# A change to a kernel

A Trainium2 kernel in raw Bass. Each change is traced through the code before it is run; then its result is given, and at the end why.

## The inputs

The reference program's inputs, by name, type and shape:

~~~text
x: float32 [64, 128, 160]
ctx_2048: float32 [64, 77, 256]
fside_S_0: float32 [128]
L0_xattn_a1_wq: float32 [160, 1280]
L0_xattn_a1_wk: float32 [160, 1280]
L0_xattn_a1_wv: float32 [160, 1280]
L0_xattn_a1_wo: float32 [1280, 160]
L0_xattn_a1_bo: float32 [160]
L0_xattn_a2_wq: float32 [160, 1280]
L0_xattn_a2_wk: float32 [256, 1280]
L0_xattn_a2_wv: float32 [256, 1280]
L0_xattn_a2_wo: float32 [1280, 160]
L0_xattn_a2_bo: float32 [160]
L0_xattn_ff_w1: float32 [160, 1280]
L0_xattn_ff_b1: float32 [1280]
L0_xattn_ff_w2: float32 [640, 160]
L0_xattn_ff_b2: float32 [160]
L0_xattn_ln1_g: float32 [160]
L0_xattn_ln1_b: float32 [160]
L0_xattn_ln2_g: float32 [160]
L0_xattn_ln2_b: float32 [160]
L0_xattn_ln3_g: float32 [160]
L0_xattn_ln3_b: float32 [160]
L1_xattn_W_q: float32 [160, 160]
L1_xattn_W_k: float32 [256, 160]
L1_xattn_W_v: float32 [256, 160]
L1_xattn_W_k_ip: float32 [256, 160]
L1_xattn_W_v_ip: float32 [256, 160]
L1_xattn_W_out: float32 [160, 160]
L1_xattn_b_out: float32 [160]
~~~

## The kernel

This version passes the check below. Parts that the changes do not touch are left out, as marked.

~~~python
import concourse.bass as bass
from concourse import mybir
from contextlib import ExitStack
def xattn_program(nc: bass.Bass, D, out: bass.AP):
    fp32 = mybir.dt.float32
    f32r = mybir.dt.float32r
    ALU = mybir.AluOpType
    ACT = mybir.ActivationFunctionType
    AX = mybir.AxisListType.X
    x_dram, ctx_dram = D["x"], D["ctx_2048"]
    B, N, C = x_dram.shape
    T, E = ctx_dram.shape[1:]
    H, DH = 20, 64
    INNER = H * DH
    FF = 4 * C
    GB = 4
    GROUPS = B // GB
    NP = H // 2
    HB = GB // 2
    HT = HB * 128
    U0 = NP * 2
    M = C - 128
    NIP = 4
    TT = T - NIP
# ... lines 25 to 29 left out
    RING = {"q": 3, "kc": 2, "vc": 2}
# ... lines 31 to 34 left out
    F = FF // 128
    STEP = 60
    L1_SLOT = [6, 7, 9, 10, 11, 13, 14, 15, 17, 18, 22, 26, 27, 29, 33, 37, 41, 45, 49, 53]
    LAST_L1_SLOT = list(range(4, 14)) + list(range(20, 30))
    L0_SLOT = [s for s in range(STEP) if s not in L1_SLOT]
    NORM_SLOT = {(0, 0): -12, (0, 1): -2, (1, 0): 25, (1, 1): 40, (2, 0): 52, (2, 1): 65, (3, 0): 60, (3, 1): 71}
# ... lines 41 to 48 stand in the diff
    CTX1_SLOT = {0: 59, 1: 65, 2: 82, 3: 89}
    LAST_CTX1_SLOT = {0: 58, 1: 65, 2: 80, 3: 85}
    ctx = ExitStack()
    with ctx:
        def sb(name, shape, dt=fp32):
            return ctx.enter_context(nc.sbuf_tensor(name, shape, dt))
# ... lines 55 to 57 left out
        q_slice = sb("q_slice", [128, RING["q"], 3, 128], f32r)
        q_split = nc.dram_tensor("q_split", [2, NP, 128, 3, 128], fp32, kind="Internal").ap()
        w_k0 = split_weights("w_k0", INNER)
        w_v0 = split_weights("w_v0", INNER)
        kc_slice = sb("kc_slice", [128, RING["kc"], 2, 2, 128], f32r)
        kc_split = nc.dram_tensor("kc_split", [NP, 128, 2, 2, 128], fp32, kind="Internal").ap()
        vc_slice = sb("vc_slice", [128, RING["vc"], 2, 2, 256], f32r)
# ... lines 65 to 76 stand in the diff
        ln_g = sb("ln_g", [128, 3, C])
        ln_b = sb("ln_b", [128, 3, C])
        bias = sb("bias", [128, 4, C])
        b_1 = sb("b_1", [128, 2 * FF // 128])
# ... lines 81 to 88 left out
        xres = sb("xres", [128, 3, HB, C])
# ... lines 90 to 101 left out
        qk = sb("qk", [128, 2, 3, HT])
        v_sb = sb("v_sb", [128, 2, HB, 4, DH])
        kx = [sb("kx0", [128, 2, 2, HB * T]), sb("kx1", [128, NP, 2, HB * T])]
        SE = sb("SE", [128, 4, 512])
# ... lines 106 to 110 left out
        later = sb("later", [128, 3, INNER])
# ... lines 112 to 118 left out
        q1st_full = sb("q1st", [128, 2 * W1 * HT], f32r)
# ... lines 120 to 139 left out
        PT = ctx.enter_context(nc.psum_tensor("PT", [128, 512], fp32))
# ... lines 141 to 185 stand in the diff
        PLAIN.append((w_2[:, :, :], D["L0_xattn_ff_w2"].rearrange("(p k) n -> k p n", k=128)))
        for w, t in (("L1_xattn_W_k_ip", w_kip), ("L1_xattn_W_v_ip", w_vip)):
            PLAIN.append((t[:, :, :], D[w].rearrange("(c k) n -> k c n", k=128)))
        PLAIN.append((w_out[:, :], D["L1_xattn_W_out"][0:128, :]))
        PLAIN.append((w_rest[96:128, :], D["L1_xattn_W_out"][128:C, :]))
        for k in range(3):
            EARLY.append((ln_g[:, k, :], D[f"L0_xattn_ln{k + 1}_g"].partition_broadcast(128)))
            EARLY.append((ln_b[:, k, :], D[f"L0_xattn_ln{k + 1}_b"].partition_broadcast(128)))
        for k, w in enumerate(("L0_xattn_a1_bo", "L0_xattn_a2_bo", "L0_xattn_ff_b2", "L1_xattn_b_out")):
            EARLY.append((bias[:, k, :], D[w].partition_broadcast(128)))
        EARLY.append((b_1[:, :], D["L0_xattn_ff_b1"].rearrange("(t p) -> p t", p=128)))
        EARLY.append((fside[:, :], D["fside_S_0"].rearrange("(p a) -> p a", a=1)))
# ... lines 198 to 241 stand in the diff
                steps = [0]
                def done(ins):
                    steps[0] += 1
                    ins.then_inc(setup_pool, 1)
                    pool.wait_ge(setup_pool, steps[0])
# ... lines 247 to 268 left out
                done(g.affine_select(out=own_head, in_=own_head, compare_op=ALU.is_ge, fill=0.0,
                                     base=NIP - 1, pattern=[[NIP, H], [0, D1]], channel_multiplier=-1))
                pk = pick[:, :, :].rearrange("p b (h n) -> p b h n", n=NIP)
                done(g.memset(pick[:, :, :], 0.0))
# ... lines 273 to 284 stand in the diff
                 "qk_done", "kc_done", "v_done",
# ... lines 286 to 289 left out
                 "qq_done", "n20_done", "d_chain", "tail_part", "sip_done", "sipe_done", "mask_done",
# ... lines 291 to 297 stand in the diff
                  ("vc", lambda name: name[0] == "v" and 2 * name[2] >= U0)]
        def l1_slots(g):
            return L1_SLOT if g < GROUPS - 1 else LAST_L1_SLOT
        UNIT_AT = {}
        for g in range(GROUPS):
# ... lines 303 to 313 left out
        FIRST, LAST = -STEP // 4, STEP * GROUPS + STEP
# ... lines 315 to 319 left out
        def slots(at):
            table = {}
            for t, what in at:
                table.setdefault(t, []).append(what)
            return lambda t: table.get(t, [])
        products_at = slots((product_slot(UNIT_AT[t]), UNIT_AT[t]) for t in sorted(UNIT_AT))
        outputs_at = slots((product_slot(UNIT_AT[t]) + OUT_LAG - PV_LAG, UNIT_AT[t]) for t in sorted(UNIT_AT))
        NORMS = sorted((STEP * g + s, g, k, h) for g in range(GROUPS) for (k, h), s in NORM_SLOT.items())
        NORM = {x[1:]: i for i, x in enumerate(NORMS)}
        REAL_NORM = {x[1:]: i for i, x in enumerate([y for y in NORMS if y[2] < 3])}
        norms_at = slots((x[0], x[1:]) for x in NORMS)
        preps_at = slots((STEP * g + PREP_SLOT[h], (g, h)) for g in range(GROUPS) for h in range(2))
# ... lines 332 to 340 stand in the diff
                           for g in range(GROUPS) for h in range(2) for w in range(W1)]
                          + [(STEP * g + K1_SLOT[1] + 1 + w, ("k1", g, 1, w)) for g in range(GROUPS) for w in range(W1)])
        late_at = slots(
            [(t, ("v", u[1], u[2] // 2)) for t, u in UNIT_AT.items() if u[0] == "l0" and u[2] % 2 == 0]
# ... lines 345 to 354 left out
        def qk_at(t):
            if l0_at(t + 2) is None:
                return []
            g, n = l0_at(t + 2)[1:]
            return [("qk", g, n)] + ([("kc", g, n - U0)] if U0 <= n < U0 + NP else [])
        JOBS = [j for t in range(FIRST, LAST) for j in qk_at(t) + late_at(t)]
        JOB = {name: n for n, name in enumerate(JOBS)}
        NTH, seen = {}, {}
        for name in JOBS:
            NTH[name] = seen[name[0]] = seen.get(name[0], 0) + 1
        SLICE = {}
        for name in JOBS:
            for kind, own in SLICED:
# ... lines 368 to 378 stand in the diff
                        "ctx1": "gv_done", "ipT": "ipT_done", "ip": "o1_done", "oT1": "o1T_done", "y": "y_done"}
            return S[freed_by[name[0]]], NTH[name]
        def bank(name):
            return PG[JOB[name] % len(PG)]
# ... lines 383 to 394 left out
        with nc.Block() as block:
# ... lines 396 to 400 left out
            def _(sp):
                def load_context(g, h):
                    if h == 0 and g >= 1:
                        sp.wait_ge(S["h_done"], NTH[("ff", g - 1, 2 * F - 1)])
                    elif h == 1:
                        sp.wait_ge(S["job_full"], JOB[("cT", g, 0)] + 1)
# ... lines 407 to 409 left out
                def store(g, b):
                    sp.wait_ge(S["y_done"], GB * g + b + 1)
                    sp.dma_start(out[GB * g + b], x1[:, b, :]).then_inc(S[f"out_done{b // HB}"], 16)
                def load_x(g, h):
                    g0, h0 = divmod(2 * g + h - 3, 2)
                    if g0 >= 0:
                        sp.wait_ge(S["down_added"], NTH[("down", g0, h0)])
                    sp.dma_start(x_of(g, h), x_dram[GB * g + HB * h:GB * g + HB * h + HB].rearrange("b n c -> n b c"))\
                        .then_inc(S[f"x_in{(2 * g + h) % 3}"], 16)
                def load_slice(kind, i):
# ... lines 420 to 452 stand in the diff
                        if kind == "q1":
                            sp.wait_ge(S["q1_done"], 2 * g + h + 1)
                            if g > 0:
                                sp.wait_ge(S["s_done"], PLACE[("l1", g - 1, W1 * (HB * h + HB) - 1)] + 1)
                            for k, src in enumerate((q1_hi, q1_lo, q1_hi)):
                                sp.dma_start(q1st[32 * k:32 * k + 32, h, w, :].bitcast(fp32), src[row:row + 32, r, :].bitcast(fp32))\
                                    .then_inc(S[f"q1_in{h}{w}"], 16)
                        else:
                            sp.wait_ge(S["k1_done"], 2 * g + 2)
                            if g > 0:
                                sp.wait_ge(S["kbd_done"], GB * W1 * g)
# ... lines 464 to 473 left out
                for h in range(2):
                    sp.wait_ge(S[f"out_done{h}"], 16 * HB * GROUPS)
            @block.tensor
            def _(pe):
# ... lines 478 to 497 left out
                def ctx_rows(ps, w, c0, n, b, rows):
                    for c in range(2):
                        for i, (hw, hc) in enumerate(SPLIT3):
                            last = mm(ps, cT[:, c, hc, TS * b:TS * b + rows], w[:, c, hw, c0:c0 + n],
                                      start=(c == 0 and i == 0), stop=(c == 1 and i == 2))
                    return last
# ... lines 504 to 510 stand in the diff
                    pe.wait_ge(S["nT_dve"], NORM[(g, k, h)] + 1)
                def job(name):
                    kind, g, i = name[0], name[1], name[-1]
                    if JOB[name] >= len(PG):
# ... lines 515 to 521 stand in the diff
                            for b in range(HB):
                                last = tr(ps[:, TS * (HB * c + b):TS * (HB * c + b + 1)],
                                          cin[:, b, 128 * c:128 * c + 128], ident[0:TS, 0:TS])
                    elif kind == "xT":
# ... lines 526 to 530 left out
                    elif kind == "qk":
# ... lines 532 to 537 stand in the diff
                            last = rows160(ps[:, HT:2 * HT], w_k0, 128 * p, h)
                    elif kind == "kc":
# ... lines 540 to 543 left out
                        last = ctx_cols(ps[:, 0:GB * TS], kc_slice[:, s, :, :, :], 0, 0, GB * TS)
                    elif kind == "v":
# ... lines 546 to 551 stand in the diff
                                last = rows160_out(o, w_v0, 128 * p, 256, h, b)
                            else:
                                last = ctx_rows(o, vc_slice[:, s, :, :, :], 0, 256, HB * h + b, T)
                    elif kind == "ff":
                        h, t = i // F, i % F
# ... lines 557 to 560 left out
                    elif kind == "down":
                        pe.wait_ge(S["h_done"], NTH[("ff", g, F * i + F - 1)])
# ... lines 563 to 604 left out
                    last.then_inc(S["job_full"], 1)
                def wo(g, n):
                    m, p = NL0 * g + n, n % NP
# ... lines 608 to 614 stand in the diff
                    for b in range(HB):
                        last = mm(PW[:, C * b:C * b + C], OTs[:, n % 2, 128 * b:128 * b + 128], w_o[n // U0][:, p, :],
                                  start=(p == 0 and b == 0), stop=(p == NP - 1), skip_group_check=True)
                    last.then_inc(S["wo_done"], 1)
                def scores(u):
# ... lines 620 to 626 left out
                    if layer == "l0":
# ... lines 628 to 630 left out
                        if n >= U0:
                            pe.wait_ge(S["kc_done"], NP * g + p + 1)
# ... lines 633 to 701 left out
            def _(act):
                a_ = nc.scalar.activation
                def take(name):
                    act.wait_ge(S["job_full"], JOB[name] + 1)
                    return bank(name)
                def job(name):
                    kind, g, i = name[0], name[1], name[-1]
                    if kind == "cT":
                        w = HB * TS
                        a_(cT[:, :, 0, w * i:w * i + w], take(name)[:, 0:2 * w].rearrange("p (c n) -> p c n", c=2),
                           ACT.Copy).then_inc(S["cT_act"], 1)
# ... lines 713 to 715 left out
                    elif kind == "qk":
                        ps = take(name)
                        last = a_(qk[:, i % 2, 0, :], ps[:, 0:HT], ACT.Copy, scale=SCALE0)
                        if i < U0:
                            for e in range(2):
                                last = a_(qk[DH * e:DH * e + DH, i % 2, 1 + e, :], ps[DH * e:DH * e + DH, HT:2 * HT],
                                          ACT.Copy)
# ... lines 723 to 728 stand in the diff
                                last = a_(kx[h][rows, i if h else i % 2, e, :].rearrange("p (b t) -> p b t", t=T),
                                          ps[rows, HB * TS * h:HB * TS * h + HB * TS].rearrange("p (b t) -> p b t", t=TS)[:, :, 0:T],
                                          ACT.Copy)
# ... lines 732 to 746 left out
                    elif kind == "k1":
# ... lines 748 to 752 left out
                        a_(k1_hi[:, r, :, TT:T], ps[:, GB * TS:GB * TS + GB * NIP].rearrange("p (b t) -> p b t", t=NIP),
                           ACT.Copy).then_inc(S["k1_hi"], 1)
# ... lines 755 to 761 left out
                    elif kind == "ipT":
                        a_(ipTs[:, :], take(name)[0:H * NIP, 0:128], ACT.Copy).then_inc(S["ipT_done"], 1)
                    elif kind == "oT1":
                        a_(o1T[:, :], take(name)[:, 0:256], ACT.Copy).then_inc(S["o1T_done"], 1)
                def ot_out(u):
# ... lines 767 to 771 left out
                    a_(OTs[:, n % 2, :], PVS[place % len(PVS)][:, 0:HT], ACT.Copy).then_inc(S["ots_done"], 1)
                def pt_out(u):
# ... lines 774 to 778 left out
                    a_(PTs[0:J, place % 3, :], PT[0:J, :], ACT.Copy).then_inc(S["pts_done"], 1)
# ... lines 780 to 794 left out
                def context_squares(g, h):
# ... lines 796 to 798 left out
                    for b in range(HB):
# ... lines 800 to 812 stand in the diff
                            ot_out(u)
                    if t in UNIT_AT:
                        exp(UNIT_AT[t])
                    for name in qk_at(t):
# ... lines 817 to 819 left out
                    for g, b, part in tails_at(t):
                        if part == 3:
                            act.wait_ge(S["sip_done"], GB * g + b + 1)
                            e = sip[:, b % 2, :, :]
                            a_(e, e, ACT.Exp).then_inc(S["sipe_done"], 1)
                    for g, h in preps_at(t):
# ... lines 826 to 833 stand in the diff
                chain = [0]
# ... lines 835 to 838 left out
                def take(name):
                    dve.wait_ge(S["job_full"], JOB[name] + 1)
# ... lines 841 to 847 stand in the diff
                    for b in range(HB):
# ... lines 849 to 886 left out
                def job(name):
# ... lines 888 to 899 left out
                    elif kind == "xT":
# ... lines 901 to 903 left out
                        v.tensor_tensor(nT[64:128, n, 1, :], ps[64:128, HT:2 * HT], nT[64:128, n, 1, :].bitcast(fp32),
                                        ALU.subtract).then_inc(S["nT_dve"], 1)
# ... lines 906 to 922 left out
                    elif kind == "k1":
# ... lines 924 to 927 left out
                        v.tensor_tensor(k1_lo[:, r, :, TT:T],
                                        ps[:, GB * TS:GB * TS + GB * NIP].rearrange("p (b t) -> p b t", t=NIP),
                                        k1_hi[:, r, :, TT:T].bitcast(fp32), ALU.subtract).then_inc(S["k1_done"], 1)
                    elif kind == "q1":
                        ps = take(name)
                        dve.wait_ge(S["q1_hi"], 2 * g + i + 1)
                        v.scalar_tensor_tensor(q1_lo[:, :, :].rearrange("p r n -> p (r n)"), ps[:, :], SCALE1,
                                               q1_hi[:, :, :].rearrange("p r n -> p (r n)").bitcast(fp32),
                                               ALU.mult, ALU.subtract).then_inc(S["q1_done"], 1)
# ... lines 937 to 955 left out
                def block_out(g, n):
                    dve.wait_ge(S["wo_done"], NL0 * g + n + 1)
                    dve.wait_ge(S["bias_added"], NORM[(g, n // U0, n // NP % 2)] + 1)
# ... lines 959 to 961 left out
                def softmax_in(u):
# ... lines 963 to 967 left out
                    if layer == "l1":
                        b, w = n // W1, n % W1
                        if w == 0 and GB * g + b >= 2:
                            dve.wait_ge(S["job_full"], JOB[("ipT",) + divmod(GB * g + b - 2, GB)] + 1)
# ... lines 972 to 982 left out
                def unit_out(u):
# ... lines 984 to 998 left out
                    gp = SE[:, place % 4, 0:4 * TT].rearrange("p (i j) -> p i j", j=TT)
                    v.tensor_tensor(gp, o[:, :, D1:D1 + TT], gp, ALU.mult).then_inc(S["on_done"], 1)
                    dve.wait_ge(S["on_done"], j)
                    v.tensor_reduce(qq[:, b % 2, 4 * w:4 * w + 4], gp, AX, ALU.add).then_inc(S["qq_done"], 1)
                def image_scores(g, b, part):
# ... lines 1004 to 1015 left out
                    else:
                        dve.wait_ge(S["tail_part"], 4 * j + 2)
                        v.tensor_reduce(r20[:, 1, :], e, AX, ALU.max).then_inc(S["tail_part"], 1)
# ... lines 1019 to 1035 stand in the diff
                        dve.wait_ge(S["sipe_done"], j + 1)
                        then(v.tensor_reduce(r20[:, 2, :], e, AX, ALU.add))
# ... lines 1038 to 1043 left out
                for t in range(FIRST, LAST):
# ... lines 1045 to 1066 left out
                    for g, b, part in tails_at(t):
                        if 0 <= part < 3:
# ... lines 1069 to 1076 stand in the diff
                own = [0]
                def then(ins):
# ... lines 1079 to 1081 left out
                def rstd_of(g, k, h):
                    pool.wait_ge(S["ln_stats"], REAL_NORM[(g, k, h)] + 1)
                    then(gp.tensor_scalar(vp[:, :].unsqueeze(2), mv[:, :, 1:2], EPS_LN, None, ALU.add))
                    gp.tensor_tensor(rstd[:, :], vp[:, :], p_mhalf[:, 0:HB], ALU.pow).then_inc(S["rstd_done"], 1)
# ... lines 1086 to 1108 left out
                def own_keys(g, k):
# ... lines 1110 to 1112 left out
                    if j > 3:
                        pool.wait_ge(S["s_done"], PLACE[("l1",) + divmod(j - 4, GB * W1)] + 1)
# ... lines 1115 to 1121 stand in the diff
                        normalise(UNIT_AT[t])
                    for g, k, h in norms_at(t - 1):
# ... lines 1124 to 1129 left out
                    for g, h in preps_at(t):
                        pool.wait_ge(S["c_sq"], HB * (2 * g + h + 1))
                        gp.tensor_tensor(cst[:, 1, :], cst[:, 0, :], p_half[0:TS, 0:HB], ALU.pow).then_inc(S["c_pow"], 1)
# ... lines 1133 to 1156 left out
~~~

## The check

Each version is built for the chip and then run in the instruction-level simulator with its race detector on. The run must end, and the outputs must be finite and agree with the reference within bounds. A version can fail by a data race, a semaphore race, a deadlock, NaN or inf, wrong values, a read of memory that it has not written, or a refusal by the build. The simulator fills memory that was never written with NaN and refuses most reads of bytes that still belong to an earlier tile.

## Change 1, to the kernel above

~~~diff
--- before.py
+++ after.py
@@ -41,8 +41,12 @@
     FF_SLOT = [56, 56, 56, 56, 56, 68, 68, 68, 68, 68]
     Q1_SLOT = [62, 73]
     PREP_SLOT = [23, 30]
-    LATER_SLOT, PLAIN_SLOT, SPLIT_LAG, COPY_LAG = 0, -2, 2, 3
-    SLICE_SLOT = {"kc": 14, "vc": 14}
+    SPLIT_SLOT = [-12, -12, -2, -1, 20, 21, 23, 24, 24, 24, 24, 25]
+    SPLIT_LOAD = [None, None, None, None, 1, 2, 3, 4, 4, 4, 4, 18]
+    RAW_LOAD = {"kc": 22, "vc": 26}
+    KEYS_ZERO = 27
+    LEAD = {"q": 2, "kc": 1, "vc": 1}
+    PLAIN_SLOT = 48
     VIP_SLOT = 58
     K1_SLOT = (52, 58)
     PT_LAG, PV_LAG, OUT_LAG = 1, 2, 3
@@ -65,12 +69,11 @@
         vc_split = nc.dram_tensor("vc_split", [NP // 2, 128, 2, 2, 256], fp32, kind="Internal").ap()
         w_o = [sb("w_o0", [128, NP, C]), sb("w_o1", [128, NP, C])]
         w_1 = split_weights("w_1", 2 * FF)
-        w_2 = sb("w_2", [128, FF // 128, C])
+        plain = sb("plain", [128, F + 4, C])
+        w_2, w_kip, w_vip = plain[:, 0:F, :], plain[:, F:F + 2, :], plain[:, F + 2:F + 4, :]
         w_q1 = split_weights("w_q1h", C)
         w_k1 = sb("w_k1h", [128, 2, 2, C], f32r)
         w_v1 = sb("w_v1h", [128, 2, 2, C], f32r)
-        w_kip = sb("w_kip", [128, 2, C])
-        w_vip = sb("w_vip", [128, 2, C])
         w_out = sb("w_out", [128, C])
         w_rest = sb("w_rest", [128, C])
         small = sb("small", [128, C])
@@ -141,45 +144,42 @@
         PVS = [ctx.enter_context(nc.psum_tensor(f"PV{i}", [128, 512], fp32)) for i in range(2)]
         def sem(name):
             return ctx.enter_context(nc.semaphore(name))
-        stage_in = [sem(f"stage_in{i}") for i in range(4)]
         wo_in = sem("wo_in")
-        low_used = sem("low_used")
-        stage_used = sem("stage_used")
         plain_in = sem("plain_in")
-        hi_done = sem("hi_done")
         setup_pool = sem("setup_pool")
+        early_in = sem("early_in")
+        x_first = sem("x_first")
+        raw_in = {k: sem(f"raw_{k}") for k in ("q", "kc", "vc")}
+        split_in = [sem(f"split_in{i}") for i in range(12)]
         copied = sem("copied")
-        early_in = sem("early_in")
-        TEMP = [q1st_full[:, 0:INNER], q1st_full[:, INNER:2 * INNER],
-                vc_slice[:, :, :, :, :].rearrange("p i c h n -> p (i c h n)")[:, 0:INNER]]
-        def copied_to(split, term, n):
-            return split.rearrange("p k n -> k p n"), term.rearrange("k (p n) -> k p n", n=n)
+        keys_zero = sem("keys_zero")
+        plain_row = plain[:, :, :].rearrange("p k n -> p (k n)")
+        keys_row = kx[1][:, :, :, :].rearrange("p a e n -> p (a e n)")
+        terms = [q1st_full[:, 0:INNER], q1st_full[:, INNER:2 * INNER],
+                 vc_slice[:, :, :, :, :].rearrange("p i c h n -> p (i c h n)")[:, 0:INNER]]
         def rest_of(w):
             return [(w[128:C, :], M * r, M * r + M) for r in range(4)]
-        def q_parts(a):
-            w, q = D[f"L0_xattn_a{a + 1}_wq"], q_split[a]
-            return [([(w[0:128, :], 0, 128)], TEMP[0], TEMP[1], INNER,
-                     [copied_to(q[:, :, 0, :], TEMP[0], 128), copied_to(q[:, :, 1, :], TEMP[1], 128)]),
-                    (rest_of(w), TEMP[2 - 2 * a], None, INNER, [copied_to(q[:, :, 2, :], TEMP[2 - 2 * a], 128)])]
-        def own_parts(name, tiles):
+        def own_parts(name, tiles, raw, rem_raw):
             w = D[name]
-            n = w.shape[1]
-            return [([(w[0:128, :], 0, 128)], tiles[0][:, :], tiles[1][:, :], n, []),
-                    (rest_of(w), tiles[2][:, :], None, n, [])]
-        def context_parts(name, split, n):
-            w = D[name]
-            return [([(w[128 * c:128 * c + 128, :], 0, 128)], TEMP[0], TEMP[1], INNER,
-                     [copied_to(split[:, :, c, 0, :], TEMP[0], n), copied_to(split[:, :, c, 1, :], TEMP[1], n)])
-                    for c in range(2)]
-        q0 = q_parts(0)
-        SPLITS = q0[0:1] + own_parts("L0_xattn_a1_wk", w_k0) + q0[1:2] + own_parts("L0_xattn_a1_wv", w_v0)
-        RESTS = [i for i, x in enumerate(SPLITS) if x[2] is None]
-        LATER = context_parts("L0_xattn_a2_wk", kc_split, 128) + q_parts(1) + context_parts("L0_xattn_a2_wv", vc_split, 256)
-        LATER += own_parts("L0_xattn_ff_w1", w_1) + own_parts("L1_xattn_W_q", w_q1)
-        for name, tile in (("L1_xattn_W_k", w_k1), ("L1_xattn_W_v", w_v1)):
-            for c in range(2):
-                LATER.append(([(D[name][128 * c:128 * c + 128, :], 0, 128)], tile[:, c, 0, :], tile[:, c, 1, :], C, []))
-        stage = [SE[:, 0:3, :].rearrange("p a b -> p (a b)")] + [later[:, i, :] for i in range(3)]
+            return [([(w[0:128, :], 0, 128)], tiles[0][:, :], tiles[1][:, :], raw, []),
+                    (rest_of(w), tiles[2][:, :], None, rem_raw, [])]
+        def context_part(name, tile, raw):
+            return ([(D[name].rearrange("(c k) n -> k c n", k=128), 0, 128)], tile[:, :, 0, :], tile[:, :, 1, :],
+                    raw.rearrange("p (c n) -> p c n", c=2), [])
+        def copied_to(j):
+            return q_split[1, :, :, j, :].rearrange("p k n -> k p n"), terms[j].rearrange("k (p n) -> k p n", n=128)
+        SPLITS = (own_parts("L0_xattn_a1_wk", w_k0, SE[:, 0:3, :].rearrange("p a b -> p (a b)")[:, 0:INNER], plain_row[:, 0:INNER])
+                  + own_parts("L0_xattn_a1_wv", w_v0, later[:, 0, :], later[:, 1, :])
+                  + own_parts("L0_xattn_ff_w1", w_1, later[:, 0, :], later[:, 1, :]))
+        q1_parts = own_parts("L0_xattn_a2_wq", terms, later[:, 2, :], keys_row[:, 0:INNER])
+        SPLITS.append(q1_parts[0][0:4] + ([copied_to(0), copied_to(1)],))
+        SPLITS += own_parts("L1_xattn_W_q", w_q1, plain_row[:, 0:C], plain_row[:, C:2 * C])
+        SPLITS.append(context_part("L1_xattn_W_k", w_k1, plain_row[:, 2 * C:4 * C]))
+        SPLITS.append(context_part("L1_xattn_W_v", w_v1, plain_row[:, 4 * C:6 * C]))
+        SPLITS.append(q1_parts[1][0:4] + ([copied_to(2)],))
+        q_raw = keys_row[:, 0:2 * INNER].rearrange("p (j n) -> p j n", j=2)
+        kc_raw = [later[:, 0, :], later[:, 1, :]]
+        vc_raw = [later[:, 2, :], plain_row[:, 0:INNER]]
         EARLY, PLAIN = [], []
         for a, w in enumerate(("L0_xattn_a1_wo", "L0_xattn_a2_wo")):
             PLAIN.append((w_o[a][:, :, :], D[w].rearrange("(p k) n -> k p n", k=128)))
@@ -198,44 +198,25 @@
         with nc.Block() as block:
             @block.sync
             def _(sp):
-                def load(i):
+                sp.dma_start(xres[:, 0, :, :], x_dram[0:HB].rearrange("b n c -> n b c")).then_inc(x_first, 16)
+                for i in range(2):
                     for src, p0, p1 in SPLITS[i][0]:
-                        sp.dma_start(stage[i % 4][p0:p1, 0:INNER], src).then_inc(stage_in[i % 4], 16)
-                for i in range(4):
-                    load(i)
-                for dst, src in EARLY:
-                    sp.dma_start(dst, src, allow_slow_non_contiguous=True).then_inc(early_in, 16)
-                for i in range(len(SPLITS)):
-                    sp.wait_ge(stage_used, i + 1)
-                    if i in RESTS:
-                        sp.wait_ge(low_used, RESTS.index(i) + 1)
-                    if i + 4 < len(SPLITS):
-                        load(i + 4)
-                    for dst, src in SPLITS[i][4]:
-                        sp.dma_start(dst, src.bitcast(fp32)).then_inc(copied, 16)
-                sp.wait_ge(early_in, 16 * len(EARLY))
-                sp.wait_ge(copied, 16 * sum(len(x[4]) for x in SPLITS))
+                        sp.dma_start(SPLITS[i][3][p0:p1], src).then_inc(split_in[i], 16)
+                w = D["L0_xattn_a1_wq"]
+                sp.dma_start(q_raw[:, 0, :], w[0:128, :]).then_inc(raw_in["q"], 16)
+                for src, p0, p1 in rest_of(w):
+                    sp.dma_start(q_raw[p0:p1, 1, :], src).then_inc(raw_in["q"], 16)
+                for i in range(2, 4):
+                    for src, p0, p1 in SPLITS[i][0]:
+                        sp.dma_start(SPLITS[i][3][p0:p1], src).then_inc(split_in[i], 16)
             @block.scalar
             def _(act):
-                count = [0, 0, 0, 0]
-                for i, (parts, hi, lo, n, _) in enumerate(SPLITS):
-                    count[i % 4] += 16 * len(parts)
-                    act.wait_ge(stage_in[i % 4], count[i % 4])
-                    nc.scalar.activation(hi, stage[i % 4][:, 0:n], mybir.ActivationFunctionType.Copy)\
-                        .then_inc(hi_done, 1)
+                for dst, src in EARLY:
+                    act.dma_start(dst, src, allow_slow_non_contiguous=True).then_inc(early_in, 16)
             @block.vector
             def _(dve):
                 nc.vector.memset(gv[:, :, :, :], 1.0)
                 nc.vector.memset(qk[:, :, :, :], 0.0)
-                for i, (parts, hi, lo, n, _) in enumerate(SPLITS):
-                    s = stage[i % 4]
-                    dve.wait_ge(hi_done, i + 1)
-                    if lo is not None:
-                        nc.vector.tensor_tensor(lo, s[:, 0:n], hi.bitcast(fp32), ALU.subtract).then_inc(stage_used, 1)
-                    else:
-                        nc.vector.tensor_tensor(hi[M:2 * M], s[M:2 * M, 0:n], hi[M:2 * M].bitcast(fp32), ALU.subtract)\
-                            .then_inc(stage_used, 1)
-                dve.wait_ge(stage_used, len(SPLITS))
             @block.gpsimd
             def _(pool):
                 g = nc.gpsimd
@@ -273,12 +254,6 @@
                 done(g.affine_select(out=pk, in_=pk, compare_op=ALU.not_equal, fill=1.0, base=0,
                                      pattern=[[-NIP, GB], [0, H], [-1, NIP]], channel_multiplier=1))
                 done(g.memset(kx[0][:, :, :, :], 0.0))
-                done(g.memset(kx[1][:, :, :, :], 0.0))
-                for i in RESTS:
-                    hi, s, rows = SPLITS[i][1], stage[i % 4], slice(3 * M, 4 * M)
-                    pool.wait_ge(hi_done, i + 1)
-                    g.tensor_tensor(hi[rows], s[rows, 0:INNER], hi[rows].bitcast(fp32), ALU.subtract).then_inc(low_used, 1)
-                    pool.wait_ge(low_used, RESTS.index(i) + 1)
         names = ["x_in0", "x_in1", "x_in2", "c_in", "out_done0", "out_done1", "job_full",
                  "ln_stats", "ln_t", "rstd_done", "nx_done", "nT_act", "nT_dve", "bias_added",
                  "c_sq", "c_pow", "c_dve", "cT_act", "cT_dve",
@@ -291,7 +266,9 @@
                  "ipT_done", "o1_done", "o1T_done", "y_done", "pool_own"]
         names += [f"q1_in{h}{w}" for h in range(2) for w in range(W1)] + [f"k1_in{w}" for w in range(W1)]
         names += [f"{kind}_in{i}" for kind in RING for i in range(RING[kind])]
-        names += ["later_in0", "later_in1", "later_in2", "later_hi", "later_used", "later_copied"]
+        names += [f"{kind}_{what}" for kind in RING for what in ("high", "made")]
+        names += [f"{kind}_stored{i}" for kind in RING for i in range(RING[kind])]
+        names += ["split_high", "split_done"]
         S = {n: sem(n) for n in names}
         SLICED = [("q", lambda name: name[0] == "qk"),
                   ("kc", lambda name: name[0] == "kc"),
@@ -332,9 +309,10 @@
         tails_at = slots((tail_slot(g, b) + d, (g, b, d)) for g in range(GROUPS) for b in range(GB) for d in range(-1, 9))
         contexts_at = slots((max(FIRST, STEP * g + (PREP_SLOT[0] + 2 if h else FF_SLOT[-1] + 1 - STEP)), (g, h))
                             for g in range(GROUPS) for h in range(2))
-        later_at = slots((LATER_SLOT + 2 * i, i) for i in range(len(LATER)))
+        splits_at = slots((s, i) for i, s in enumerate(SPLIT_SLOT))
+        split_loads_at = slots((s, i) for i, s in enumerate(SPLIT_LOAD) if s is not None)
         xs_at = slots((max(FIRST, STEP * (g - 1) + (FF_SLOT[0] + 2 if h else FF_SLOT[F] + 2 - STEP)), (g, h))
-                      for g in range(GROUPS) for h in range(2))
+                      for g in range(GROUPS) for h in range(2) if g + h)
         def ctx1_slot(g, b):
             return STEP * g + (CTX1_SLOT if g < GROUPS - 1 else LAST_CTX1_SLOT)[b]
         stacks_at = slots([(STEP * g + Q1_SLOT[h] + 1 + w, ("q1", g, h, w))
@@ -368,11 +346,32 @@
                 if own(name):
                     SLICE[name] = (kind, sum(1 for x in SLICE.values() if x[0] == kind))
         NAME_OF = {x: name for name, x in SLICE.items()}
-        AFTER_COPIES = [("qk", 0, U0), ("kc", 0, 0), ("v", 0, U0 // 2)]
+        JOB_SLOT = {name: t for t in range(FIRST, LAST) for name in qk_at(t) + late_at(t)}
+        FIRST_USE = {}
+        for name in JOBS:
+            if name in SLICE and not (name[0] == "qk" and name[2] >= U0):
+                kind = SLICE[name][0]
+                what = {"q": (name[2] // U0, name[2] % NP), "kc": name[2], "vc": name[2] % (NP // 2)}[kind]
+                FIRST_USE.setdefault((kind, what), SLICE[name])
+        MADE = set(FIRST_USE.values())
         AFTER_SPLITS = next(name for name in JOBS if name[0] in ("ff", "q1", "k1", "ctx1"))
-        JOB_SLOT = {name: t for t in range(FIRST, LAST) for name in qk_at(t) + late_at(t)}
-        slices_at = slots((JOB_SLOT[NAME_OF[(kind, i - RING[kind])]] + 1 if i >= RING[kind] else
-                           SLICE_SLOT.get(kind, FIRST), (kind, i)) for kind, i in NAME_OF)
+        makes_at = slots((JOB_SLOT[NAME_OF[x]] - LEAD[x[0]], x) for x in sorted(MADE))
+        stores_at = slots((JOB_SLOT[NAME_OF[x]] - LEAD[x[0]] + 1, x) for x in sorted(MADE))
+        slices_at = slots((JOB_SLOT[NAME_OF[(kind, i - RING[kind])]] + 1, (kind, i))
+                          for kind, i in NAME_OF if (kind, i) not in MADE)
+        def made_up_to(kind, i):
+            return sum(1 for k, j in MADE if k == kind and j <= i)
+        def made_in_slot(kind, r, i):
+            return sum(1 for k, j in MADE if k == kind and j <= i and j % RING[kind] == r)
+        def slice_tile(kind, i):
+            r = i % RING[kind]
+            if kind == "q":
+                return q_slice[:, r, :, :]
+            return kc_slice[:, r, :, :, :] if kind == "kc" else vc_slice[:, r, :, :, :]
+        def slice_dram(kind, name):
+            if kind == "q":
+                return q_split[name[2] // U0, name[2] % NP]
+            return kc_split[name[2]] if kind == "kc" else vc_split[name[2] % (NP // 2)]
         def read_out(name):
             freed_by = {"xT": "nT_dve", "qk": "qk_done", "kc": "kc_done", "v": "v_done", "cT": "cT_dve", "ff": "h_done",
                         "down": "down_added", "q1": "q1_done", "k1": "k1_done", "vip": "vip_done",
@@ -420,33 +419,50 @@
                     n = RING[kind]
                     if i >= n:
                         sp.wait_ge(S["job_full"], JOB[NAME_OF[(kind, i - n)]] + 1)
-                    name = NAME_OF[(kind, i)]
-                    if name in AFTER_COPIES:
-                        sp.wait_ge(S["later_copied"], 16 * sum(len(x[4]) for x in LATER))
-                    if kind == "q":
-                        src, dst = q_split[name[2] // U0, name[2] % NP], q_slice[:, i % RING[kind], :, :]
-                    if kind == "kc":
-                        src, dst = kc_split[name[2]], kc_slice[:, i % RING[kind], :, :, :]
-                    if kind == "vc":
-                        src, dst = vc_split[name[2] % (NP // 2)], vc_slice[:, i % RING[kind], :, :, :]
-                    sp.dma_start(dst.bitcast(fp32), src).then_inc(S[f"{kind}_in{i % n}"], 16)
+                    if NAME_OF[(kind, i)] == ("qk", 0, U0):
+                        sp.wait_ge(copied, 16 * 3)
+                    if (kind, i - 1) in MADE:
+                        for r in range(n):
+                            sp.wait_ge(S[f"{kind}_stored{r}"], 16 * made_in_slot(kind, r, i))
+                    sp.dma_start(slice_tile(kind, i).bitcast(fp32), slice_dram(kind, NAME_OF[(kind, i)]))\
+                        .then_inc(S[f"{kind}_in{i % n}"], 16)
+                def store_slice(kind, i):
+                    sp.wait_ge(S[f"{kind}_made"], made_up_to(kind, i))
+                    sp.dma_start(slice_dram(kind, NAME_OF[(kind, i)]), slice_tile(kind, i).bitcast(fp32))\
+                        .then_inc(S[f"{kind}_stored{i % RING[kind]}"], 16)
+                def load_split(i):
+                    if i < len(SPLITS) - 1:
+                        sp.wait_ge(S["split_done"], 4)
+                    else:
+                        sp.wait_ge(S["q_made"], NP)
+                    for src, p0, p1 in SPLITS[i][0]:
+                        sp.dma_start(SPLITS[i][3][p0:p1], src).then_inc(split_in[i], 16)
+                def load_raw(kind):
+                    sp.wait_ge(S["split_done"], 6 if kind == "kc" else len(SPLITS) - 1)
+                    w = D["L0_xattn_a2_wk" if kind == "kc" else "L0_xattn_a2_wv"]
+                    for c, raw in enumerate(kc_raw if kind == "kc" else vc_raw):
+                        sp.dma_start(raw, w[128 * c:128 * c + 128, :]).then_inc(raw_in[kind], 16)
                 for t in range(FIRST, LAST):
-                    for i in later_at(t - COPY_LAG):
-                        if LATER[i][4]:
-                            sp.wait_ge(S["later_used"], i + 1)
-                        for dst, src in LATER[i][4]:
-                            sp.dma_start(dst, src.bitcast(fp32)).then_inc(S["later_copied"], 16)
-                    for i in later_at(t):
-                        if i >= 3:
-                            sp.wait_ge(S["later_used"], i - 2)
-                        for src, p0, p1 in LATER[i][0]:
-                            sp.dma_start(later[p0:p1, i % 3, 0:LATER[i][3]], src).then_inc(S[f"later_in{i % 3}"], 16)
+                    for kind, i in stores_at(t):
+                        store_slice(kind, i)
+                    for i in splits_at(t - 1):
+                        if SPLITS[i][4]:
+                            sp.wait_ge(S["split_done"], i + 1)
+                        for dst, src in SPLITS[i][4]:
+                            sp.dma_start(dst, src.bitcast(fp32)).then_inc(copied, 16)
                     for kind, i in slices_at(t):
                         load_slice(kind, i)
+                    if t in (FIRST, 6):
+                        w, src = PLAIN[0 if t == FIRST else 1]
+                        sp.dma_start(w, src, allow_slow_non_contiguous=True).then_inc(wo_in, 16)
+                    for i in split_loads_at(t):
+                        load_split(i)
+                    for kind, slot in RAW_LOAD.items():
+                        if t == slot:
+                            load_raw(kind)
                     if t == PLAIN_SLOT:
-                        sp.dma_start(PLAIN[0][0], PLAIN[0][1], allow_slow_non_contiguous=True).then_inc(wo_in, 16)
-                    if t == LATER_SLOT + 1:
-                        for dst, src in PLAIN[1:]:
+                        sp.wait_ge(S["vc_made"], NP // 2)
+                        for dst, src in PLAIN[2:]:
                             sp.dma_start(dst, src, allow_slow_non_contiguous=True).then_inc(plain_in, 16)
                     for kind, g, h, w in stacks_at(t):
                         r, row = (0, 32 * w) if w < 4 else (1, 96)
@@ -504,7 +520,10 @@
                 def slice_in(name):
                     kind, i = SLICE[name]
                     n = RING[kind]
-                    pe.wait_ge(S[f"{kind}_in{i % n}"], 16 * (i // n + 1))
+                    if (kind, i) in MADE:
+                        pe.wait_ge(S[f"{kind}_made"], made_up_to(kind, i))
+                    else:
+                        pe.wait_ge(S[f"{kind}_in{i % n}"], 16 * (i // n + 1 - made_in_slot(kind, i % n, i)))
                     return i % n
                 def wait_nT(g, k, h):
                     pe.wait_ge(S["nT_act"], NORM[(g, k, h)] + 1)
@@ -515,7 +534,8 @@
                         pe.wait_ge(*read_out(JOBS[JOB[name] - len(PG)]))
                     ps = bank(name)
                     if name == AFTER_SPLITS:
-                        pe.wait_ge(S["later_used"], len(LATER))
+                        pe.wait_ge(S["split_done"], len(SPLITS))
+                        pe.wait_ge(plain_in, 16 * (len(PLAIN) - 2))
                     if kind == "cT":
                         pe.wait_ge(S["c_dve"], HB * (2 * g + i + 1))
                         for c in range(2):
@@ -532,6 +552,8 @@
                         a, h, p = i // U0, i // NP % 2, i % NP
                         if p == 0:
                             wait_nT(g, a, h)
+                        if (g, i) == (0, 0):
+                            pe.wait_ge(S["split_done"], 2)
                         s = slice_in(name)
                         last = rows160(ps[:, 0:HT], [q_slice[:, s, j, :] for j in range(3)], 0, h)
                         if a == 0:
@@ -546,6 +568,8 @@
                         a, h, p = 2 * i // U0, 2 * i // NP % 2, 2 * i % NP
                         if a == 1:
                             s = slice_in(name)
+                        elif (g, i) == (0, 0):
+                            pe.wait_ge(S["split_done"], 4)
                         for b in range(HB):
                             o = ps[0:K0[a], 256 * b:256 * b + 256]
                             if a == 0:
@@ -608,7 +632,7 @@
                     if m == 0:
                         pe.wait_ge(wo_in, 16)
                     if m == U0:
-                        pe.wait_ge(plain_in, 16 * (len(PLAIN) - 1))
+                        pe.wait_ge(wo_in, 32)
                     pe.wait_ge(S["ots_done"], m + 1)
                     if p == 0 and m > 0:
                         pe.wait_ge(S["x_done"], block_of(g, n))
@@ -723,6 +747,8 @@
                         last.then_inc(S["qk_done"], 1)
                     elif kind == "kc":
                         ps = take(name)
+                        if (g, i) == (0, 0):
+                            act.wait_ge(keys_zero, 1)
                         for h in range(2):
                             for e in range(2):
                                 rows = slice(DH * e, DH * e + DH)
@@ -800,13 +826,28 @@
                         if g + h + b:
                             act.wait_ge(S["c_sq"], HB * (2 * g + h) + b)
                         a_(csq, cin[:, b, :], ACT.Square, accum_out=cst[:, 0, b:b + 1]).then_inc(S["c_sq"], 1)
-                def later_high(i):
-                    parts, hi, lo, n, copies = LATER[i]
-                    act.wait_ge(S[f"later_in{i % 3}"], 16 * sum(len(x[0]) for x in LATER[i % 3:i + 1:3]))
-                    before = sum(len(x[4]) for x in LATER[0:i])
-                    if copies and before:
-                        act.wait_ge(S["later_copied"], 16 * before)
-                    a_(hi, later[:, i % 3, 0:n], ACT.Copy).then_inc(S["later_hi"], 1)
+                def split_high(i):
+                    parts, hi, lo, raw, _ = SPLITS[i]
+                    act.wait_ge(split_in[i], 16 * len(parts))
+                    a_(hi, raw, ACT.Copy).then_inc(S["split_high"], 1)
+                def slice_high(kind, i):
+                    n, name, tile = RING[kind], NAME_OF[(kind, i)], slice_tile(kind, i)
+                    act.wait_ge(raw_in[kind], 16 * (5 if kind == "q" else 2))
+                    if kind == "vc" and i == 0:
+                        act.wait_ge(copied, 16 * 3)
+                    if i >= n:
+                        act.wait_ge(S["job_full"], JOB[NAME_OF[(kind, i - n)]] + 1)
+                        if made_in_slot(kind, i % n, i - 1):
+                            act.wait_ge(S[f"{kind}_stored{i % n}"], 16 * made_in_slot(kind, i % n, i - 1))
+                    if kind == "q":
+                        p = name[2] % NP
+                        a_(tile[:, 0:3:2, :], q_raw[:, :, 128 * p:128 * p + 128], ACT.Copy).then_inc(S["q_high"], 1)
+                    else:
+                        c0, w = (128 * name[2], 128) if kind == "kc" else (256 * (name[2] % (NP // 2)), 256)
+                        for c, whole in enumerate(kc_raw if kind == "kc" else vc_raw):
+                            last = a_(tile[:, c, 0, :], whole[:, c0:c0 + w], ACT.Copy)
+                        last.then_inc(S[f"{kind}_high"], 1)
+                act.wait_ge(early_in, 16 * len(EARLY))
                 for t in range(FIRST, LAST):
                     for u in outputs_at(t):
                         if u[0] == "l0":
@@ -826,8 +867,10 @@
                         context_squares(g, h)
                     for name in late_at(t):
                         job(name)
-                    for i in later_at(t - SPLIT_LAG):
-                        later_high(i)
+                    for i in splits_at(t):
+                        split_high(i)
+                    for kind, i in makes_at(t):
+                        slice_high(kind, i)
             @block.vector
             def _(dve):
                 v = nc.vector
@@ -841,7 +884,12 @@
                     return bank(name)
                 def norm_stats(g, k, h):
                     if k == 0:
-                        dve.wait_ge(S[f"x_in{(2 * g + h) % 3}"], 16 * ((2 * g + h) // 3 + 1))
+                        if g + h == 0:
+                            dve.wait_ge(x_first, 16)
+                            dve.wait_ge(early_in, 16 * len(EARLY))
+                        else:
+                            m = 2 * g + h
+                            dve.wait_ge(S[f"x_in{m % 3}"], 16 * (m // 3 + (1 if m % 3 else 0)))
                     else:
                         dve.wait_ge(S["x_done"], 4 * g + 2 * (k - 1) + h + 1)
                     x, i = x_of(g, h), REAL_NORM[(g, k, h)] + 1
@@ -1019,17 +1067,33 @@
                         dve.wait_ge(S["tail_part"], 4 * j + 3)
                         v.tensor_tensor(e, e, r20[:, 1, :].unsqueeze(2).to_broadcast([128, H, NIP]), ALU.subtract)\
                             .then_inc(S["sip_done"], 1)
-                def later_low(i):
-                    parts, hi, lo, n, copies = LATER[i]
-                    s = later[:, i % 3, 0:n]
-                    dve.wait_ge(S["later_hi"], i + 1)
+                def split_low(i):
+                    parts, hi, lo, raw, _ = SPLITS[i]
+                    dve.wait_ge(S["split_high"], i + 1)
                     if lo is not None:
-                        v.tensor_tensor(lo, s, hi.bitcast(fp32), ALU.subtract).then_inc(S["later_used"], 1)
+                        v.tensor_tensor(lo, raw, hi.bitcast(fp32), ALU.subtract).then_inc(S["split_done"], 1)
                     else:
                         for r in (1, 3):
                             rows = slice(M * r, M * r + M)
-                            last = v.tensor_tensor(hi[rows], s[rows], hi[rows].bitcast(fp32), ALU.subtract)
-                        last.then_inc(S["later_used"], 1)
+                            last = v.tensor_tensor(hi[rows], raw[rows], hi[rows].bitcast(fp32), ALU.subtract)
+                        last.then_inc(S["split_done"], 1)
+                def slice_low(kind, i):
+                    name, tile = NAME_OF[(kind, i)], slice_tile(kind, i)
+                    dve.wait_ge(S[f"{kind}_high"], made_up_to(kind, i))
+                    if kind == "q":
+                        p = name[2] % NP
+                        cols = slice(128 * p, 128 * p + 128)
+                        v.tensor_tensor(tile[:, 1, :], q_raw[:, 0, cols], tile[:, 0, :].bitcast(fp32), ALU.subtract)
+                        for r in (1, 3):
+                            rows = slice(M * r, M * r + M)
+                            last = v.tensor_tensor(tile[rows, 2, :], q_raw[rows, 1, cols], tile[rows, 2, :].bitcast(fp32),
+                                                   ALU.subtract)
+                    else:
+                        c0, w = (128 * name[2], 128) if kind == "kc" else (256 * (name[2] % (NP // 2)), 256)
+                        for c, whole in enumerate(kc_raw if kind == "kc" else vc_raw):
+                            last = v.tensor_tensor(tile[:, c, 1, :], whole[:, c0:c0 + w], tile[:, c, 0, :].bitcast(fp32),
+                                                   ALU.subtract)
+                    last.then_inc(S[f"{kind}_made"], 1)
                 def image_probs(g, b, part):
                     e, j = sip[:, b % 2, :, :], GB * g + b
                     if part == 3:
@@ -1069,8 +1133,10 @@
                             image_scores(g, b, part)
                         elif 3 <= part < 5:
                             image_probs(g, b, part)
-                    for i in later_at(t - SPLIT_LAG):
-                        later_low(i)
+                    for i in splits_at(t):
+                        split_low(i)
+                    for kind, i in makes_at(t):
+                        slice_low(kind, i)
             @block.gpsimd
             def _(pool):
                 gp = nc.gpsimd
@@ -1115,7 +1181,11 @@
                     gp.tensor_tensor(kbd[:, j % 3, :, :], k1st[:, w, b, :].unsqueeze(1).to_broadcast([96, 4, T]),
                                      head_of_row[0:96, :].unsqueeze(2).to_broadcast([96, 4, T]), ALU.mult)\
                         .then_inc(S["kbd_done"], 1)
+                pool.wait_ge(early_in, 16 * len(EARLY))
                 for t in range(FIRST, LAST):
+                    if t == KEYS_ZERO:
+                        pool.wait_ge(S["split_done"], len(SPLITS))
+                        gp.memset(kx[1][:, :, :, :], 0.0).then_inc(keys_zero, 1)
                     if t + 2 in UNIT_AT and l0_at(t + 2) is None:
                         own_keys(*UNIT_AT[t + 2][1:])
                     if l0_at(t) is not None:
~~~

### Trace

1. Hunks in order.
- Constants: `SPLIT_SLOT`, `SPLIT_LOAD`, `RAW_LOAD`, `KEYS_ZERO = 27`, `LEAD`, `PLAIN_SLOT = 48`.
- SBUF: `w_2`, `w_kip`, `w_vip` become views of one `plain` tile.
- Semaphores: the staging ones go; `x_first`, `raw_in`, `split_in`, `keys_zero` come. `SPLITS` has 12 entries, with raw data in `SE`, `plain`, `later`, `kx[1]`.
- First block: on SP and ACT only loads remain, with no splitting and no final waits; the `kx[1]` memset leaves.
- Names: `*_high`, `*_made`, `*_stored{i}`, `split_high`, `split_done`.
- Tables: `FIRST_USE`, `MADE`, `makes_at`, `stores_at`, a new `slices_at`.
- SP: `load_slice`, `store_slice`, `load_split`, `load_raw`; both w_o loads use `wo_in`.
- PE: `slice_in` and waits on `split_done`, `plain_in`, `wo_in`.
- ACT, DVE: `split_high/low`, `slice_high/low`, `x_first`. Pool: late memset of `kx[1]`.

2. Sizes. C = 160 and M = 32, since `rest_of` fills four 32-row bands from `w[128:C]`. INNER = 1280, FF = 640, F = 5. `plain` has 9 × 160 = 1440 columns, which hold the 1280 raw columns. The old `w_2`, `w_kip` and `w_vip` were 5 + 2 + 2 rows of C, so space does not grow there.

3. Are the raw areas reused too early? Split 4 loads `later[:, 0, :]` and waits `split_done` 4, so split 2, the earlier user, is finished. `load_raw("kc")` waits 6, which covers splits 4 and 5. `load_raw("vc")` waits `len(SPLITS) - 1` = 11, covering split 6 in `later[:, 2, :]` and splits 7 to 10 in `plain`. Split 11 overwrites the q raw data after `wait_ge(S["q_made"], NP)`. `PLAIN[2:]` waits `vc_made` 5. These waits are enough for the memory.

4. Is `kx[1]` zeroed in time? Pool waits `split_done` 12, and ACT waits `keys_zero` before its first kc write. Split 11 itself follows `q_made` 10. That order holds.

5. Does `wo_in` have a mixed wait? `PLAIN[0]` at FIRST and `PLAIN[1]` at slot 6 both add 16, and PE waits 16 at m = 0. The Trainium skill says two DMAs in flight on one semaphore can fill a count together. Before slot 6, SP stores slice 6 at slot 5, which needs ACT's slot 4 work, itself behind the exp of a later unit. Whether the PE passed its m = 0 wait before that unit's scores stands in the PE loop, which is left out. This stays possible, not shown.

6. Operands. In `split_low` and `slice_low` both SBUF inputs start on the same partition (32 or 96), so the two-quadrant warning is not met. Each final increment sits on the last DVE instruction of a FIFO engine.

7. Which slices are MADE? For q, names with n < 20 give keys (0, n % 10), first seen at n = 0..9, so q slices 0..9. For kc, 0..9. For vc, v indices 10..19 are slices 0..9, and `% (NP // 2)` makes slices 0..4 the first uses. Slices from q 10 and vc 5 on are loads.

8. SP order for q. `L0_SLOT` starts 0, 1, 2, 3, 4, 5, 8, 12, 16, 19. With these slots in group 0 (the lines that fill `UNIT_AT` are left out), `qk_at` puts job n two slots earlier: n = 0 at -2, n = 7 at 10, n = 9 at 17. Makes stand 2 before the job and stores 1 after the make. First trips: slice 0 is made at -4, stored at -3. Slice 6 is made at 4, stored at 5. Slice 9 is made at 15, stored at 16.

9. When is q slice 10 loaded? `slices_at` uses `JOB_SLOT[NAME_OF[(kind, i - RING[kind])]] + 1`: the job of slice 7 at 10, plus 1, is slot 11. There `if (kind, i - 1) in MADE` is true for (q, 9). The loop runs r = 0, 1, 2 with `made_in_slot("q", r, 10)`: slices 0, 3, 6, 9 give 4; 1, 4, 7 give 3; 2, 5, 8 give 3. So SP waits for `q_stored0` >= 64.

10. Who brings `q_stored0` to 64? Only `store_slice`, on the same SP program. Stores of 0, 3 and 6 give 48. The fourth is the store of slice 9, at slot 16, behind the wait of slot 11. SP cannot reach it. No other engine increments `q_stored0`.

11. Could the hidden `UNIT_AT` rescue this? If units 7, 8, 9 were in consecutive slots, load and store would share one slot, and `stores_at` runs first, so q could pass. The vc case does not depend on that. Slice 5 loads at T(slice 3) + 1, where T is the slot of the v job. Slice 4 is stored at T(slice 4) - 1 + 1 = T(slice 4). The v jobs sit at even units, with an odd unit between them, so T(slice 4) >= T(slice 3) + 2. With the printed slots: n = 26 at 43, n = 28 at 46; load at 44, store at 46. The load waits `vc_stored0` >= 48 (slices 0, 2, 4), and only 32 can have come. SP stops there as well.

12. kc at the boundary: slice 10 belongs to group 1, its load follows the job of slice 8 at slot 44, thus 45; the store of slice 9 is at 45 - 1 + 1 = 45, and stores run first in a slot. That one closes.

13. What follows from SP standing at slot 11? It issues neither the store of slice 9 nor the load of q slice 10. PE then waits at `slice_in` for `q_in1` >= 16 at job n = 10 for ever. ACT's split 11 also waits on `split_in[11]`, issued at slot 18, and pool on `split_done` 12.

14. Weighing. The SP self-wait is met on every schedule, through q at slot 11 with the printed slots and through vc in any case. The `wo_in` sharing is possible only and rests on unseen PE order. The memory reuses checked close. The forecast is a deadlock of the sync queue on its own later store.

Verdict before the run: it deadlocks (chance of passing: 4 in 100).

### Result

The version deadlocked.

~~~text
DeadlockException: Deadlock detected!
simulate(): machine quiescent with 37 timeline(s) still parked — deadlock:
  core 0 I-194: parked on SemWait { wait: SyncWait { sync_type: semaphore, id: 210, ant_name: Some("q_stored0"), wait_mode: sem_ge_imm, wait_value: Some(64), wait_reg: None }, receive_overhead_ns: 0 }
  core 0 I-37951: parked on SemWait { wait: SyncWait { sync_type: semaphore, id: 128, ant_name: Some("job_full"), wait_mode: sem_ge_imm, wait_value: Some(18), wait_reg: None }, receive_overhead_ns: 8 }
  core 0 I-3926: parked on SemWait { wait: SyncWait { sync_type: semaphore, id: 198, ant_name: Some("q_in1"), wait_mode: sem_ge_imm, wait_value: Some(16), wait_reg: None }, receive_overhead_ns: 29 }
[cut]
~~~

## Trying a fix

Steps 9 to 11 name this fault: I-194 is SP parked at `q_stored0` 64, and `vc` has the same order. The message is cut. Each load needs only its slot's last store and its source's store, both already issued; `load_slice` is the shared place.

~~~diff
--- before.py
+++ after.py
@@ -422,7 +422,7 @@
                     if NAME_OF[(kind, i)] == ("qk", 0, U0):
                         sp.wait_ge(copied, 16 * 3)
-                    if (kind, i - 1) in MADE:
-                        for r in range(n):
-                            sp.wait_ge(S[f"{kind}_stored{r}"], 16 * made_in_slot(kind, r, i))
+                    if (kind, i - n) in MADE:
+                        for j in (i - n, i - made_up_to(kind, i)):
+                            sp.wait_ge(S[f"{kind}_stored{j % n}"], 16 * made_in_slot(kind, j % n, j))
                     sp.dma_start(slice_tile(kind, i).bitcast(fp32), slice_dram(kind, NAME_OF[(kind, i)]))\
                         .then_inc(S[f"{kind}_in{i % n}"], 16)
~~~

Load q 10 now waits for stores 7 and 0, and vc 5 for stores 3 and 0, all issued earlier by SP. The first ring of loads covers every store between them, so later loads need no further wait. A partial wait such as `q_stored0` 16 is safe, because ACT waits for that count before making slice 3. The remaining risk is a fault the deadlock hid, such as the shared `wo_in` or the later reuse of raw areas. Chance of passing: 80 in 100.

The patched version passed the check.

The run confirms that the deadlock is gone and that the reduced waits satisfy the race detector; the patched version was not run on a chip. The patch cures the fault in the `q` and `vc` rings and gives up nothing of the change; by step 12 the `kc` ring did not have it. "Each load needs only its slot's last store and its source's store" is false: every load past the first ring also needs `job_full`, and the one for `("qk", 0, U0)` needs `copied`. No run tested the `kc` or `vc` waits alone.

## Why change 1 failed

The deciding rule comes from the code: one queue's program runs in order, so a wait must not count an increment that only a later instruction of that program brings. Before the change, the copies that the sync queue waited for, counted by `copied` or `later_copied`, had all been issued by it earlier. Each engine has its own instruction stream by the Trainium skill's architecture page, so a chip would hang as well; not run.

The trace in hindsight. The forecast was right. Steps 8 to 10 decided it.

Step 13 is false in "ACT's split 11 also waits on `split_in[11]`": its slot is 25, but ACT takes qk job 10 at slot 18 and gets no further than that wait on `job_full`, since PE never finishes that job. Its "and pool on `split_done` 12" is false too: that wait stands at slot 27, but at slot 19 pool waits for `rs_done` >= 10, which needs ACT's exp of slot 19, and ACT never gets there.

Steps 7, 11 and 12 recount correctly; the `vc` stop of step 11 was never reached, since q stops first. Step 8 used printed slots for the left-out `UNIT_AT` lines; the result bears it out. Step 5's shared `wo_in` rested on left-out lines; the patched version keeps it, and the check, with its race detector on, accepted it.

Step 6's "(32 or 96)" fits only the subtractions on bands 1 and 3; the others in `split_low` and `slice_low` start at partition 0 on both inputs. Its conclusion stands.

To carry over. When stores and loads of a ring share one issuing queue, list for each wait which stores the queue has already issued at that slot; a wait sized by all the made slices up to an index can include one issued later.
